# A change to a kernel

A Trainium2 kernel in raw Bass. Each change is traced through the code before it is run; then its result is given, and at the end why.

## The inputs

The reference program's inputs, by name, type and shape:

~~~text
x: float32 [16, 128, 256]
ctx_1024: float32 [16, 128, 256]
g_xattn: float32 [1]
g_ffn: float32 [1]
L0_xattn_ln_g: float32 [256]
L0_xattn_ln_b: float32 [256]
L0_xattn_cln_g: float32 [256]
L0_xattn_cln_b: float32 [256]
L0_xattn_Wq: float32 [256, 1024]
L0_xattn_Wkv: float32 [256, 128]
L0_xattn_Wo: float32 [1024, 256]
L0_xattn_Wff1: float32 [256, 2048]
L0_xattn_Wff2: float32 [1024, 256]
L0_ffn_gate_w: float32 [8, 256]
L0_ffn_up_w: float32 [8, 256, 256]
L0_ffn_up_b: float32 [8, 256]
L0_ffn_down_w: float32 [8, 256, 256]
L0_ffn_down_b: float32 [8, 256]
L0_ffn_sh_up_w: float32 [256, 256]
L0_ffn_sh_up_b: float32 [256]
L0_ffn_sh_down_w: float32 [256, 256]
L0_ffn_sh_down_b: float32 [256]
~~~

## The kernel

This version passes the check below. Parts that the changes do not touch are left out, as marked.

~~~python
from contextlib import ExitStack
import numpy as np
import concourse.bass as bass
from concourse import mybir
F32 = mybir.dt.float32
F32R = mybir.dt.float32r
I32 = mybir.dt.int32
ALU = mybir.AluOpType
ACT = mybir.ActivationFunctionType
AX = mybir.AxisListType
P = 128
NB, D = 16, 256
H, DH = 16, 64
FF = 1024
NE, HID = 8, 256
KT = D // P
# ... lines 17 to 44 left out
CHUNKS_A = ["wkv", "wq0", "wq1", "ff1_0", "ff2_0", "wo_0", "ff1_1", "ff1_2", "ff2_1", "wo_1", "ff1_3"]
# ... lines 46 to 49 left out
NCA = len(CHUNKS_A)
NPOS = NE + 1
STEPS = 4
ST = 4 * P
TPS = ST // P
TILES = 2 * NB + NE - 1
WINDOW = 4
NWIN = (TILES + 1) // WINDOW
SHIFT = 3
assert (TILES - 3) % WINDOW == 0
NTOK = NB * P
REGION = NTOK + P
PAD_ROW = NE * REGION
NPAD = NE - 1
# ... lines 64 to 70 stand in the diff
USE_DOWN = [2, 4, 6, 8]
NUSE = 10
RING = 8
def program(nc, x, ctx_in, g_xattn, g_ffn, ln_g, ln_b, cln_g, cln_b, Wq, Wkv, Wo, Wff1, Wff2,
            gate_w, up_w, up_b, down_w, down_b, sh_up_w, sh_up_b, sh_down_w, sh_down_b, out):
    stack = ExitStack()
    with stack:
        def sb(name, shape, dt=F32):
            return stack.enter_context(nc.sbuf_tensor(name, shape, dt))
        def sem(name):
            return stack.enter_context(nc.semaphore(name))
# ... lines 82 to 93 left out
        ones, before = gate_t[:, 4 * NE:4 * NE + P], gate_t[:, 4 * NE + P:4 * NE + 2 * P]
# ... lines 95 to 102 left out
        xs_t = sb("xs", [P, 1024 + NB * D])
        slow_stage, xs = xs_t[:, 0:1024], xs_t[:, 1024:].rearrange("p (b n) -> p b n", n=D)
        ct = sb("ct", [P, 2, D])
# ... lines 106 to 108 left out
        acts = sb("acts", [P, 9 * 512], F32R)
        cnT, xnT, uT = [[acts[:, 512 * i:512 * (i + 1)].rearrange("p (k n) -> p k n", k=2) for i in (n, n + 1)]
                        for n in (0, 2, 4)]
        pT = [acts[:, 512 * i:512 * (i + 1)] for i in (6, 7)]
        oT = [acts[:, 4096 + D * i:4096 + D * (i + 1)].rearrange("p (k n) -> p k n", k=2) for i in (0, 1)]
# ... lines 114 to 133 left out
        xmT = [xmT_t[:, 0:KT], xmT_t[:, KT:2 * KT]]
# ... lines 135 to 137 left out
        routing = sb("routing", [P, 180])
        place_at = iter(range(0, 180, 2))
        def route(width, dt=F32):
# ... lines 141 to 143 left out
            t = routing[:, at:at + width]
# ... lines 145 to 152 left out
        hist = [route(NE), route(NE)]
        weight8 = routing[:, 0:4 * NE].rearrange("p (t c e) -> p t c e", t=2, c=2)
        rank = route(2 * NE).rearrange("p (t e) -> p t e", t=2)
        slots8 = routing[:, 0:4 * NE].rearrange("p (t c e) -> p t c e", t=2, c=2)
        slot_f = route(4).rearrange("p (t c) -> p t c", t=2)
        slot = route(4, I32)
        taken = route(NE)
        iota_e = route(NE)
        token_step = route(2, I32)
# ... lines 162 to 164 left out
            return rows[:, :, D:ROW].rearrange("p t (e k) -> p t e k", k=2)[:, :, :, k:k + 1].rearrange(
                "p t e k -> p t (e k)")
        tokens, tokens_last = [pairs(rows, 0).bitcast(I32) for rows in (xrow, xrow_last)]
# ... lines 168 to 195 stand in the diff
        hsT = [wkv, odd_h]
        pad_pairs = [flat_ct[:, 2 * NE * i:2 * NE * (i + 1)].rearrange("p (e k) -> p e k", k=2) for i in range(3)]
        ys = norm_probs.rearrange("p a n -> p (a n)")
        hh = q_t.rearrange("p a m n -> p (a m n)").rearrange("p (s a m n) -> p s a m n", s=2, a=2, m=KT)
# ... lines 200 to 205 stand in the diff
        attended = pv_ps[:, 0:GT].rearrange("p (m n) -> p m n", m=2)
        up_ps, dn_ps = bank[0:4], [*bank[5:8], bank[4]]
        rows_in = sem("rows_in")
# ... lines 209 to 215 left out
        chunk_split_done = [sem(f"chunk_split_done{n}") for n in range(NCA)]
        ring_hi_done = sem("ring_hi_done")
        ring_ready = sem("ring_ready")
# ... lines 219 to 272 left out
        table_step = sem("table_step")
        bias_split = sem("bias_split")
        bias_stored = sem("bias_stored")
        shared_brow_in = sem("shared_brow_in")
        brow_in = sem("brow_in")
# ... lines 278 to 283 stand in the diff
        xg_ready = sem("xg_ready")
        tile_up_filled = sem("tile_up_filled")
        tile_silu_done = sem("tile_silu_done")
# ... lines 287 to 292 left out
        up_filled = sem("up_filled")
        silu_done = sem("silu_done")
        hh_done = sem("hh_done")
        h_ready = sem("h_ready")
        dn_filled = sem("dn_filled")
        gl_filled = sem("gl_filled")
        dn_freed = sem("dn_freed")
        written = sem("written")
        stored = sem("stored")
        block = stack.enter_context(nc.Block())
        def buffer(n):
            if n < NCA:
                i = n % NSTAGE
                return (stage[:, i, :] if i < 2 else spare[:, 0:1024] if i == 2 else slow_stage), i
            i = (0, 1, 3, 0, 1, 3, 2, 0, 1)[n - NCA]
            return (stage[:, i, :] if i < 2 else pr.rearrange("p s h n -> p (s h n)") if i == 2
                    else slow_stage), i
        def tile_loop(eng, step):
            for t in range(-2, WINDOW + 2):
                step(t, t % 4, None)
            with eng.Fori(1, (TILES - 3) // WINDOW - 1) as i:
                for j in range(WINDOW):
                    step(i * WINDOW + (2 + j), (2 + j) % 4, (i, j))
            for t in range(TILES - 1 - WINDOW, TILES + 2):
                step(t, t % 4, None)
        def runs(t):
            return not isinstance(t, int) or 0 <= t < TILES
        def chunk_split(n):
            c, (src, _) = CHUNKS_A[n], buffer(n)
            i = int(c[-1])
            if c.startswith("wq"):
                return src, wq[0][:, i, :], wq[1][:, i, :]
# ... lines 325 to 329 left out
        def expert_split(c):
            dst = shared if c == 0 else experts[:, (c - 1) * 2048:c * 2048].rearrange("p (m k n) -> p m k n", m=4, k=KT)
            return buffer(NCA + c)[0].rearrange("p (m k n) -> p m k n", m=2, k=KT), dst
        def chunk_loads(n):
            s, _ = buffer(n)
            if n >= NCA:
                c = n - NCA
                s = s.rearrange("p (m k n) -> p m k n", m=2, k=KT)
                pair = (sh_up_w, sh_down_w) if c == 0 else (up_w[c - 1], down_w[c - 1])
# ... lines 339 to 345 left out
            if name.startswith("ff1"):
                src = Wff1.rearrange("(k p) (h n) -> p k h n", p=P, h=2)[:, :, :, 256 * i:256 * i + 256]
                dst = s.rearrange("p (k h n) -> p k h n", k=KT, h=2)
                return [(dst[:, k], src[:, k]) for k in range(KT)]
# ... lines 350 to 355 left out
        def split(eng, n):
            eng.wait_ge(chunk_split_done[n] if n < NCA else ring_ready, 1 if n < NCA else n - NCA + 1)
        def turned_values(b):
            return b[:, 0:2 * P].rearrange("p (i n) -> p i n", i=2)[:, :, DH:P]
        def tiles_of(rows, j):
            return rows[2 + TPS * j:2 + TPS * j + TPS].rearrange("b p d -> p b d")
# ... lines 362 to 364 left out
        def _(sp):
            def load_x(g):
                sp.dma_start(xs[:, 2 * g:2 * g + 2, :], x[2 * g:2 * g + 2].rearrange("b p d -> p b d")
                             ).then_inc(x_in[g], 16)
            def load_ctx(g):
                if g > 0:
                    sp.wait_ge(cnorm_done, g)
                sp.dma_start(ct[:, :, :], ctx_in[2 * g:2 * g + 2].rearrange("b p d -> p b d")
                             ).then_inc(ctx_loaded, 16)
            def load_chunk(n):
                buf = buffer(n)[1]
                before = [m for m in range(n) if buffer(m)[1] == buf]
                if before:
                    split(sp, before[-1])
                for dst, src in chunk_loads(n):
                    sp.dma_start(dst, src).then_inc(stage_full[buf], 16)
            load_ctx(0)
            load_x(0)
            for n in range(NCA):
# ... lines 384 to 388 left out
                load_x(g)
            sp.wait_ge(bias_split, 2)
            for a in range(2):
# ... lines 392 to 397 stand in the diff
            for g in range(3, NG):
                load_ctx(g)
            sp.wait_ge(bias_stored, 16 * 6)
            sp.wait_ge(mix_filled, mix_index("V", NG - 2, False, False) + 1)
            for a in range(2):
                sp.dma_start(shared_brow[a:a + 1, :].bitcast(F32), bias_rows[a, 2 * NE:2 * NE + 1]
                             ).then_inc(shared_brow_in, 16)
            sp.wait_ge(pad_done, 3)
            sp.wait_ge(starts_done, 1)
            for e in range(NE):
                first = sp.value_load(start_at[0:1, e:e + 1], min_val=0, max_val=PAD_ROW - AHEAD)
                sp.dma_start(slot_rows[bass.ds(first, AHEAD)].rearrange("(a p) n -> p a n", p=P),
                             pad_row.unsqueeze(1).broadcast_to((P, AHEAD // P, ROW))).then_inc(pads_stored, 16)
            pads = slot_rows[PAD_ROW:IDLE_ROW].rearrange("(a p) n -> p a n", p=P)
            sp.dma_start(pads[:, :, 0:D], pad_row[:, 0:D].unsqueeze(1).broadcast_to((P, NPAD, D))).then_inc(pads_stored, 16)
            for k in range(NPAD):
                sp.dma_start(pads[:, k, D:ROW], pad_pairs[k % 3].rearrange("p e k -> p (e k)")).then_inc(pads_stored, 16)
            for c in range(3, 6):
                load_chunk(NCA + c)
            sp.wait_ge(pT_filled, NG * NU)
# ... lines 418 to 433 stand in the diff
                sp.dma_start(rows_g[:, slot_of, :], by_tile[bass.ds(unit, 1), :, 0:D].rearrange("a p n -> p (a n)")
                             ).then_inc(gathered[slot_of], 16)
                sp.dma_start(meta[:, bass.ds(t, 1), :].rearrange("p a n -> p (a n)"),
                             pairs_by_tile[bass.ds(unit, 1), :, bass.ds(packed & (NE - 1), 1), :].rearrange("a p e k -> p (a e k)")
                             ).then_inc(gathered[slot_of], 16)
            by_tile = slot_rows.rearrange("(a p) n -> a p n", p=P)
# ... lines 440 to 447 stand in the diff
                load_tile(t, t)
            for t in range(4, 7):
                sp.wait_ge(gT_filled, t - 3)
                load_tile(t, t % 4)
            with sp.Fori(1, (TILES - 3) // WINDOW) as i:
                for j in range(WINDOW):
                    sp.wait_ge(gT_filled, i * WINDOW + j)
                    load_tile(i * WINDOW + (3 + j), (3 + j) % 4)
            sp.wait_ge(written, 16)
        @block.gpsimd
        def _(pool):
            pool.memset(ident[:, :], 0.0).then_inc(ident_done, 1)
            pool.wait_ge(ident_done, 1)
            pool.affine_select(out=ident[:, :], in_=ident[:, :], compare_op=ALU.not_equal, fill=1.0, base=0,
                               pattern=[[-1, P]], channel_multiplier=1).then_inc(ident_done, 1)
            pool.dma_start(dbrow[0:1, :], sh_down_b.rearrange("(a n) -> a n", a=1)).then_inc(dbrow_in, 16)
            pool.dma_start(dbrow[1:NPOS, :], down_b).then_inc(dbrow_in, 16)
# ... lines 465 to 474 left out
            pool.affine_select(out=before, in_=before.bitcast(F32), compare_op=ALU.is_gt, fill=0.0,
                               base=0, pattern=[[1, P]], channel_multiplier=-1).then_inc(sort_consts, 1)
            def split_lo(n):
                src, hi, lo = chunk_split(n)
                pool.wait_ge(chunk_hi_done, n)
                pool.tensor_tensor(lo, src, hi.bitcast(F32), ALU.subtract).then_inc(chunk_split_done[n], 1)
            def transposed_lo(dst, count, ready):
                pool.wait_ge(tfh_done, count)
                pool.tensor_tensor(dst[1][:, :, :], tf[:, :, :], dst[0][:, :, :].bitcast(F32), ALU.subtract
                                   ).then_inc(ready, 1)
            def expert_lo(c):
                src, dst = expert_split(c)
                pool.wait_ge(ring_hi_done, c + 1)
                for m in range(2):
                    for k in range(KT):
                        done = pool.tensor_tensor(dst[:, 2 * m + 1, k], src[:, m, k], dst[:, 2 * m, k].bitcast(F32),
                                                  ALU.subtract)
                done.then_inc(ring_ready, 1)
# ... lines 493 to 495 left out
            def iteration(g, first=False, last=False):
                for s in range(NU):
                    u = g * NU + s
                    pool.wait_ge(rden_done, u + 1)
                    pool.tensor_tensor(pr[:, s % 2], pr[:, s % 2],
                                       rden[:, s % 2, :].unsqueeze(2).broadcast_to((P, 4, P)),
                                       ALU.mult).then_inc(probs_ready, 1)
                    pool.wait_ge(uh_done, u + 1)
                    pool.tensor_tensor(uT[1][:, s % 2, :], uf[:, :], uT[0][:, s % 2, :].bitcast(F32),
                                       ALU.subtract).then_inc(u_ready, 1)
# ... lines 506 to 518 left out
                    if s == 2 and last:
# ... lines 520 to 525 left out
                        pool.iota(pad_row[:, D:ROW].rearrange("p (e k) -> p e k", k=2)[:, :, 0].bitcast(I32), [[0, NE]],
                                  base=0, channel_multiplier=1)
                        for i, first_token in enumerate((P, NTOK + GT, NTOK + GT + P)):
                            pool.iota(pad_pairs[i][:, :, 0].bitcast(I32), [[0, NE]], base=first_token, channel_multiplier=1)
                        pool.memset(upto.rearrange("p e f -> p (e f)"), 1.0)
                        pool.iota(iota_tile, [[1, NTAB]], base=0, channel_multiplier=0, allow_small_or_imprecise_dtypes=True)
                        pool.iota(tokens_last, [[P, 2], [0, NE]], base=NTOK, channel_multiplier=1).then_inc(pad_done, 1)
                        pool.wait_ge(pad_done, 2)
                        pool.affine_select(out=upto, in_=upto, compare_op=ALU.is_ge, fill=0.0,
# ... lines 535 to 540 left out
                    if s in (5, 6) and last:
                        expert_lo(s - 5)
# ... lines 543 to 558 left out
            expert_lo(2)
            pool.wait_ge(pads_stored, 16 * (NE + 1 + NPAD))
            pool.wait_ge(slots_done, NG)
            pool.wait_ge(row_copied, NG)
            pool.wait_ge(token_done, NG + 1)
# ... lines 564 to 582 stand in the diff
                pool.wait_ge(y_copied, t + 1)
                if t >= 1:
                    due = pool.value_load(turn[0:1, t:t + 1], min_val=0, max_val=16)
# ... lines 586 to 596 left out
                pool.indirect_dma_start(out_rows, bass.IndirectOffsetOnAxis(ap=meta[:, t, 0:1].bitcast(I32), axis=0),
                                        ys[:, at:at + D], None, compute_op=ALU.add).then_inc(y_added[t % 4], 16)
            for i in range(4):
                pool.wait_ge(y_added[i], 16 * len(range(i, TILES, 4)) + 16)
        @block.scalar
        def _(act):
            for i, v in enumerate((ln_g, ln_b, cln_g, cln_b, sh_up_b)):
                act.dma_start(rows[i:i + 1, :], v.rearrange("(a n) -> a n", a=1)).then_inc(rows_in, 16)
            act.dma_start(rows[5:5 + NE, :], up_b).then_inc(rows_in, 16)
            act.dma_start(rows[5 + NE:NROW, :], gate_w).then_inc(rows_in, 16)
            for i, v in enumerate((g_xattn, g_ffn)):
                act.dma_start(gates_in[:, i:i + 1], v.rearrange("(a n) -> a n", a=1).broadcast_to((P, 1))
                              ).then_inc(gates_loaded, 16)
            def transposed_hi(name, g, first, last, dst):
                act.wait_ge(mix_freed, mix_index(name, g, first, last) + 1)
                act.activation(dst[:, :, :], tf[:, :, :], ACT.Copy).then_inc(tfh_done, 1)
# ... lines 613 to 628 left out
            def queries_hi(pair, g, first, last):
                b = mix_ps[mix_bank(f"QP{pair}", g, first, last)]
                act.wait_ge(mix_filled, mix_index(f"QP{pair}", g, first, last) + 1)
                act.activation(q[0][:, 2 * pair:2 * pair + 2, :], halves(b, 2), ACT.Copy).then_inc(qh_done, 1)
# ... lines 633 to 697 left out
            def x1_hi(g, b):
                act.activation(xmT[0][:, :, bass.ds(g * GT, GT)], halves(b, KT), ACT.Copy).then_inc(xmh_done, 1)
# ... lines 700 to 702 left out
            def expert_hi(c):
                src, dst = expert_split(c)
                landed(act, NCA + c)
                act.activation(dst[:, 0::2], src, ACT.Copy).then_inc(ring_hi_done, 1)
            def split_hi(n):
                src, hi, _ = chunk_split(n)
                landed(act, n)
                act.activation(hi, src, ACT.Copy).then_inc(chunk_hi_done, 1)
# ... lines 711 to 728 left out
            def hidden_hi(step):
                for m in range(KT):
                    act.wait_ge(up_filled, step * KT + m + 1)
                    if step > 0:
                        act.wait_ge(h_ready, step * KT + m - KT + 1)
                    act.activation(hf[:, m, :], up_ps[2 * (step % 2) + m][:, :], ACT.Silu, bias=cols[:, m, 4:5]
                                   ).then_inc(silu_done, 1)
                    act.wait_ge(silu_done, step * KT + m + 1)
                    if m == 0 and step >= 2:
                        act.wait_ge(dn_filled, USE_DOWN[step - 2] + 1)
                    act.activation(hh[:, step % 2, 0, m, :], hf[:, m, :], ACT.Copy).then_inc(hh_done, 1)
            expert_hi(2)
# ... lines 741 to 747 stand in the diff
            hidden_hi(1)
# ... lines 749 to 754 stand in the diff
            act.wait_ge(wo_done, NG * NU)
            expert_hi(8)
            def tile_step(t, c, loop):
# ... lines 758 to 760 left out
                if runs(t - 1):
                    act.wait_ge(hT_filled, t)
                    if not (isinstance(t, int) and t < 3):
# ... lines 764 to 766 left out
                if runs(t):
                    act.wait_ge(tile_biased, t + 1)
                    if not (isinstance(t, int) and t < 2):
                        act.wait_ge(hT_filled, t - 1)
                    act.activation(hs[:, c % 2, :], biased[c % 2][:, :], ACT.Silu).then_inc(tile_silu_done, 1)
                if runs(t - 2):
                    act.wait_ge(tile_down_filled, t - 1)
                    if isinstance(t, int):
# ... lines 775 to 778 left out
                        elif n == RING // 2 - 1:
                            act.wait_ge(ring_ready, NPOS)
                    else:
                        i, j = loop
                        weight = meta[:, bass.ds(i * WINDOW + j, 1), 1:2].rearrange("p a n -> p (a n)")
                        y_at = bass.ds(act.snap((i & 1) * (WINDOW * D) + j * D), D)
# ... lines 785 to 788 left out
        def _(dve):
            def norm_step(call, k, lo, hi, g_ctx, g_x, g_x1, after):
                c = slice(lo, hi)
                if k == 0:
                    if after:
                        dve.wait_ge(*after)
                else:
                    dve.wait_ge(ln_step, ln_base(call) + k)
                if k < 3:
                    tiles = [None if g_ctx is None else [ct[:, i, :] for i in range(2)],
# ... lines 799 to 864 left out
            def values_lo(g, first, last, gn):
                b = mix_ps[mix_bank("V", g, first, last)]
                dve.wait_ge(vh_done, gn + 1)
                dve.tensor_tensor(vv[1][:, :, DH:2 * DH], turned_values(b), vv[0][:, :, DH:2 * DH].bitcast(F32),
                                  ALU.subtract).then_inc(mix_freed, 1)
            def queries_lo(pair, g, first, last, gn):
                b = mix_ps[mix_bank(f"QP{pair}", g, first, last)]
                dve.wait_ge(qh_done, gn * 4 + (pair + 1))
                dve.tensor_tensor(q[1][:, 2 * pair:2 * pair + 2, :], halves(b, 2),
                                  q[0][:, 2 * pair:2 * pair + 2, :].bitcast(F32), ALU.subtract).then_inc(mix_freed, 1)
            def early_lo(n):
                src, hi, lo = chunk_split(n)
                dve.wait_ge(chunk_hi_done, n)
                dve.tensor_tensor(lo, src, hi.bitcast(F32), ALU.subtract).then_inc(chunk_split_done[n], 1)
# ... lines 879 to 898 left out
            for i, (name, dst, ready) in enumerate((("TXc", cnT, cnT_ready), ("TXx", xnT, xnT_ready))):
                transposed(name, None, False, False, 0)
                dve.wait_ge(tfh_done, i + 1)
                dve.tensor_tensor(dst[1], tf[:, :, :], dst[0].bitcast(F32), ALU.subtract).then_inc(ready, 1)
# ... lines 903 to 911 left out
            dve.tensor_tensor(gw_t[:, 1], gate_cols, gw_t[:, 0].bitcast(F32), ALU.subtract).then_inc(gw_done, 1)
# ... lines 913 to 921 left out
            def attended_lo(u):
                dve.wait_ge(oh_done, u + 1)
                dve.tensor_tensor(oT[1][:, :, :], attended, oT[0][:, :, :].bitcast(F32), ALU.subtract
                                  ).then_inc(o_ready, 1)
            def x1_lo(g, b):
                at = bass.ds(g * GT, GT)
                dve.wait_ge(xmh_done, g + 1)
                return dve.tensor_tensor(xmT[1][:, :, at], halves(b, KT), xmT[0][:, :, at].bitcast(F32), ALU.subtract)
            def iteration(g, first=False, last=False):
# ... lines 931 to 939 left out
                for s in range(NU + 2):
                    u = g * NU + s
                    if s < NU:
# ... lines 943 to 945 left out
                        dve.tensor_reduce(nmax[:, s % 2, :], halves(sc_ps[s % 2], 4), AX.X, ALU.max, negate=True
# ... lines 947 to 960 left out
                        queries_lo(2, g, first, last, g)
                    if s in (1, 2, 3):
                        small_steps((2, 2, 1)[s - 1])
# ... lines 964 to 969 stand in the diff
                        small_steps(s)
                    if s == 5 and not last:
# ... lines 972 to 989 left out
                    if 1 <= s <= NU:
                        dve.wait_ge(pTh_done, u)
                        dve.tensor_tensor(pT[1][:, :], t_ps[:, :], pT[0][:, :].bitcast(F32), ALU.subtract
# ... lines 993 to 998 left out
                    if s < NU:
                        b = mix_ps[mix_bank(f"FF{s}", g, first, last)]
                        dve.wait_ge(tanh_done, u + 1)
                        dve.scalar_tensor_tensor(u1[:, :], th[:, :], 1.0, b[:, GT:2 * GT], ALU.add, ALU.mult
# ... lines 1003 to 1010 left out
                        dve.scalar_tensor_tensor(uf[:, :], b[:, 0:GT], 0.5, u1[:, :], ALU.mult, ALU.mult
# ... lines 1012 to 1060 left out
            def best_experts(n):
                dve.wait_ge(route_step, n * ROUTE_STEPS + 1)
                dve.tensor_tensor(gap, top[:, :, 1], top[:, :, 0], ALU.subtract).then_inc(gap_done, 1)
# ... lines 1064 to 1069 left out
            def hot_choices(n):
                dve.wait_ge(route_step, n * ROUTE_STEPS + 3)
                dve.tensor_tensor(hot, top_e.unsqueeze(3).broadcast_to((P, 2, 2, NE)),
                                  iota_e.unsqueeze(1).unsqueeze(1).broadcast_to((P, 2, 2, NE)), ALU.is_equal
                                  ).then_inc(route_step, 1)
            def choose(n):
                dve.wait_ge(route_step, n * ROUTE_STEPS + 4)
                dve.tensor_tensor(chosen[:, 0:2 * NE].rearrange("p (t e) -> p t e", t=2), hot[:, :, 0, :], hot[:, :, 1, :],
                                  ALU.add).then_inc(chosen_done, 1)
            def choice_total(n):
                dve.wait_ge(gexp_done, n + 1)
                dve.tensor_scalar(total, second, 1.0, 1e-20, ALU.add, ALU.add).then_inc(route_step, 1)
# ... lines 1082 to 1084 left out
            def choice_weights(n):
                dve.wait_ge(route_step, n * ROUTE_STEPS + 6)
                dve.tensor_scalar(weight[:, :, 0], inverse, gates[:, 1:2], None, ALU.mult)
                dve.scalar_tensor_tensor(weight[:, :, 1], second, gates[:, 1:2], inverse, ALU.mult, ALU.mult
                                         ).then_inc(route_step, 1)
            def weight_parts(n):
                dve.wait_ge(route_step, n * ROUTE_STEPS + 7)
                dve.tensor_tensor(weight8, weight.unsqueeze(3).broadcast_to((P, 2, 2, NE)), hot, ALU.mult
                                  ).then_inc(route_step, 1)
            def weight_sums(n, rows):
                dve.wait_ge(route_step, n * ROUTE_STEPS + 8)
                dve.tensor_tensor(pairs(rows, 1), weight8[:, :, 0, :], weight8[:, :, 1, :], ALU.add).then_inc(route_step, 1)
            def token_ranks(b):
                dve.tensor_tensor(rank, b[:, 0:2 * NE].rearrange("p (t e) -> p t e", t=2),
                                  taken.unsqueeze(1).broadcast_to((P, 2, NE)), ALU.add)
                return dve.tensor_copy(added, b[:, 2 * NE:3 * NE])
            def slot_parts(n):
                dve.wait_ge(route_step, n * ROUTE_STEPS + 9)
                dve.tensor_tensor(taken, taken, added, ALU.add)
                dve.tensor_tensor(slots8, rank.unsqueeze(2).broadcast_to((P, 2, 2, NE)), hot, ALU.mult
                                  ).then_inc(route_step, 1)
            def slot_sums(n):
                dve.wait_ge(route_step, n * ROUTE_STEPS + 10)
                dve.tensor_reduce(slot_f, slots8, AX.X, ALU.add).then_inc(route_step, 1)
            def slot_numbers(n):
                dve.wait_ge(route_step, n * ROUTE_STEPS + 11)
                dve.tensor_copy(slot, slot_f.rearrange("p t c -> p (t c)")).then_inc(slots_done, 1)
            def residual(g):
                dve.wait_ge(wo_done, g * NU + NU)
# ... lines 1114 to 1119 stand in the diff
            for g in range(2, NG):
                dve.wait_ge(x_in[g], 16)
            def counts_so_far(at):
                dve.scalar_tensor_tensor(hist[at][0:1, :], iota_e[0:1, :], -float(REGION), taken[0:1, :], ALU.mult, ALU.add)
# ... lines 1124 to 1132 left out
            def hidden_lo(step, ms=(0, 1)):
                for m in ms:
                    dve.wait_ge(hh_done, step * KT + m + 1)
                    dve.tensor_tensor(hh[:, step % 2, 1, m, :], hf[:, m, :], hh[:, step % 2, 0, m, :].bitcast(F32),
                                      ALU.subtract).then_inc(h_ready, 1)
            def add_shared(j):
                for pair in range(2):
                    use = USE_DOWN[j] + pair
                    at = xs[:, TPS * j + 2 * pair:TPS * j + 2 * pair + 2, :]
                    dve.wait_ge(dn_filled, use)
                    dve.wait_ge(dn_freed, use)
                    dve.scalar_tensor_tensor(at, halves(dn_ps[use % 4], 2), gates[:, 1:2], at, ALU.mult, ALU.add
                                             ).then_inc(dn_freed, 1)
            links = 0
            def link(ins):
                nonlocal links
                links += 1
                ins.then_inc(table_step, 1)
                dve.wait_ge(table_step, links)
            def tables():
                link(dve.tensor_scalar(count_i.bitcast(I32), taken[0:1, :], P - 1.0, None, ALU.add))
                link(dve.tensor_scalar(count_t.bitcast(I32), count_i.bitcast(I32), 7, None, ALU.logical_shift_right))
                link(dve.scalar_tensor_tensor(ntiles, iota_e[0:1, :], -float(REGION // P), count_t.bitcast(I32),
                                              ALU.mult, ALU.add))
                dve.tensor_scalar(past, ntiles, -16.0, 16.0 * (REGION // P) + 1.0, ALU.mult, ALU.add)
                link(dve.tensor_tensor(upto_n, upto, ntiles.unsqueeze(1).broadcast_to((1, NE, NE)), ALU.mult))
# ... lines 1159 to 1197 stand in the diff
            for k in range(LN_STEPS):
                norm_step(NG + 1, k, 4, 6, None, None, g, (x1norm_done, g))
            norm_apply(NG + 1, x_tiles(g), xrow_last[:, :, 0:D], 4, x1norm_done)
            hidden_lo(0)
            dve.wait_ge(dn_filled, USE_X1T + 1)
            x1_lo(g, dn_ps[USE_X1T % 4]).then_inc(dn_freed, 1)
# ... lines 1204 to 1210 stand in the diff
            expert_numbers(g)
            hot_choices(g)
# ... lines 1213 to 1219 left out
            token_ranks(gl[:, GT + 2 * NE:]).then_inc(dn_freed, 1)
            dve.wait_ge(dn_freed, USE_GL + 1)
            slot_parts(g)
# ... lines 1223 to 1233 stand in the diff
            experts_of = None
            def tile_step(t, c, loop):
                nonlocal experts_of
                k = loop[1] if loop else t - 2 if t < 2 else (t - 2) % WINDOW
                if t == 0 if loop is None and t < WINDOW else k == 0:
# ... lines 1239 to 1245 stand in the diff
                    dve.wait_ge(tile_up_filled, t + 1)
                    if not (isinstance(t, int) and t < 2):
                        dve.wait_ge(tile_silu_done, t - 1)
                    dve.tensor_tensor(biased[c % 2][:, :], bank[2 + c % 2][:, 0:HID], up_bias[:, bass.ds(e * HID, HID)],
                                      ALU.add).then_inc(tile_biased, 1)
                if runs(t + 2):
                    dve.wait_ge(xgh_done, t + 3)
                    dve.tensor_tensor(xg[1][:, c % 2], halves(bank[c % 2], 4)[:, 0:2, :], xg[0][:, c % 2].bitcast(F32),
# ... lines 1254 to 1263 stand in the diff
                                      hsT[0][(c + 1) % 2][:, :, :].bitcast(F32), ALU.subtract).then_inc(hT_ready, 1)
            tile_loop(dve, tile_step)
        @block.tensor
        def _(pe):
            def matmul3(ps, wts, mov, first, last):
                pe.matmul(ps, wts[1], mov[0], start=first, stop=False, skip_group_check=True)
                pe.matmul(ps, wts[0], mov[0], start=False, stop=False, skip_group_check=True)
                return pe.matmul(ps, wts[0], mov[1], start=False, stop=last, skip_group_check=True)
            def mix(name, g, first, last):
                n = mix_index(name, g, first, last)
                if not (isinstance(n, int) and n < 3):
                    pe.wait_ge(mix_freed, n - 2)
                return mix_ps[mix_bank(name, g, first, last)]
            def transposes(b, tiles):
                for i in range(2):
                    for k in range(KT):
                        done = pe.transpose(b[:, k * GT + i * P:k * GT + (i + 1) * P], tiles[:, i, k * P:(k + 1) * P],
# ... lines 1281 to 1301 left out
            def queries(pair, g, first, last, gn):
                b = mix(f"QP{pair}", g, first, last)
# ... lines 1304 to 1451 left out
            split(pe, 0)
            keys(None, False, False, 0)
            values(None, False, False, 0)
            split(pe, 1)
            split(pe, 2)
# ... lines 1457 to 1462 left out
            def down_bank(use):
                if use >= 4:
                    pe.wait_ge(dn_freed, use - 3)
                return dn_ps[use % 4]
# ... lines 1467 to 1517 stand in the diff
            def tile_step(t, c, loop):
                nonlocal experts_of
                k = loop[1] if loop else t - 2 if t < 2 else (t - 2) % WINDOW
                if loop is None and t == 0:
                    pe.wait_ge(brow_in, 32)
                    pe.wait_ge(tables_done, 2)
                    pe.wait_ge(silu_done, KT * TPS)
                if loop is None and t == -2:
                    pe.wait_ge(silu_done, KT * (TPS - 1))
                if loop is None and t == 1:
                    pe.wait_ge(dn_freed, NUSE)
                if t == 0 if loop is None and t < WINDOW else k == 0:
                    w = loop[0] if loop else max(t - 2, 0) // WINDOW
                    experts_of = pe.value_load(window[0:1, bass.ds(w, 1)])
                if runs(t):
                    e = pe.snap((experts_of >> (SHIFT * (k + 2))) & (NE - 1))
                    b = bank[2 + c % 2][:, 0:HID]
                    if loop is None and t < 4:
                        pe.wait_ge(ring_ready, e + 2)
                    elif loop is None and t == 4:
                        split(pe, NCA + NE)
                    if not (isinstance(t, int) and t < 2):
                        pe.wait_ge(tile_biased, t - 1)
                    pe.wait_ge(xg_ready, t + 1)
                    for kt in range(KT):
                        done = matmul3(b, [x[:, c % 2, kt, :] for x in xg], [expert_w(e)(a, kt, 0, HID) for a in range(2)],
# ... lines 1544 to 1587 left out
~~~

## The check

Each version is built for the chip and then run in the instruction-level simulator with its race detector on. The run must end, and the outputs must be finite and agree with the reference within bounds. A version can fail by a data race, a semaphore race, a deadlock, NaN or inf, wrong values, a read of memory that it has not written, or a refusal by the build. The simulator fills memory that was never written with NaN and refuses most reads of bytes that still belong to an earlier tile. The race detector takes semaphore waits and drains, with what follows from them, as order. Queue order serves between TensorE's matmuls and transposes, except in the row-tile case below; on another engine it does not order a compute instruction's write after an earlier compute instruction's read, whatever the distance. It also counts as data races, when nothing orders them, two engines on one PSUM bank and 32-partition quadrant, reads included; two matmuls from different row tiles of one tiling mode into one bank and quadrant; and two Pool instructions in which different Q7 cores both read or both write the same 16 partitions, the cores being counted from each operand's start partition. A wait on an engine's compute instruction covers its earlier compute instructions. Most reads of SBUF or PSUM bytes last written under another tensor's name are refused, padding included.

## Change 1, to the kernel above

~~~diff
--- before.py
+++ after.py
@@ -64,7 +64,8 @@
 IDLE_ROW = PAD_ROW + NPAD * P
 ROW = D + 2 * NE
 AHEAD = 2 * GT + P
-NTAB = 40
+NTAB = 42
+WIN_TILES = WINDOW + 2
 ROUTE_STEPS = 11
 EARLY_GROUPS, LATE_GROUPS = 3, 5
 USE_X1T, USE_GL = 0, 1
@@ -168,28 +169,27 @@
         shared = weights[:, 0:2048].rearrange("p (m k n) -> p m k n", m=4, k=KT)
         experts = weights[:, 2048:]
         shared_brow, brow = acts[:, 0:D], acts[:, D:D + NE * D]
-        up_bias = xs_t[:, 0:NE * HID]
+        up_bias = acts[:, D + NE * D:D + NE * D + NE * HID].bitcast(F32)
         biased = [u1, uf]
         consts = tf.rearrange("p k n -> p (k n)")
         pad_row = consts[:, 0:ROW]
         window = consts[0:1, 272:272 + NWIN].bitcast(I32)
-        tile_row = consts[0:1, 288:288 + 40].bitcast(I32)
-        turn_f = consts[0:1, 336:336 + TILES + 2]
-        turn = turn_f.bitcast(I32)
-        iota_tile = consts[0:1, 384:384 + NTAB]
-        upto = consts[0:1, 428:428 + NE * NE].rearrange("p (e f) -> p e f", e=NE)
-        start_at = consts[0:1, 492:492 + NE].bitcast(I32)
+        tile_row = consts[0:1, 284:284 + NTAB].bitcast(I32)
+        turn = consts[0:1, 328:328 + NTAB].bitcast(I32)
+        iota_tile = consts[0:1, 372:372 + NTAB]
+        upto = consts[0:1, 416:416 + NE * NE].rearrange("p (e f) -> p e f", e=NE)
+        start_at = consts[0:1, 480:480 + NE].bitcast(I32)
+        shares = consts[0:1, 488:488 + WIN_TILES]
+        late, early = consts[0:1, 494:494 + NE], consts[0:1, 502:502 + NE]
         meta = th[:, 0:2 * TILES].rearrange("p (t n) -> p t n", n=2)
         flat_ct = ct.rearrange("p a n -> p (a n)")
         tile_cmp = flat_ct[0:1, 0:NTAB * NE].rearrange("p (t e) -> p t e", e=NE)
-        tile_e, tile_sum, tile_m = [flat_ct[0:1, 352 + NTAB * i:352 + NTAB * (i + 1)] for i in range(3)]
-        tile_new = tile_sum
-        past = flat_ct[0:1, 472:480]
-        tile_floor, worst = past, flat_ct[0:1, 480:481]
-        overlap = consts[0:1, 428:428 + 4 * NE].rearrange("p (a e) -> p a e", e=NE)
-        ntiles, ends = flat_ct[0:1, 484:492], flat_ct[0:1, 492:500]
-        pack = flat_ct[0:1, 500:500 + NWIN]
+        tile_e, tile_sum = [flat_ct[0:1, 336 + NTAB * i:336 + NTAB * (i + 1)] for i in range(2)]
+        past, ntiles, ends = [flat_ct[0:1, 420 + NE * i:420 + NE * (i + 1)] for i in range(3)]
+        by_window = flat_ct[0:1, 444:444 + WIN_TILES * NWIN].rearrange("p (w k) -> p w k", k=WIN_TILES)
+        floor_0, floor_1, shared_turn = past, slots8[0:1, 1, 0, :], slots8[0:1, 1, 1, :]
         count_i, count_t = slots8[0:1, 0, 0, :], slots8[0:1, 0, 1, :]
+        window_f = routing[0:1, 0:NWIN]
         upto_n = flat_ct[0:1, 0:NE * NE].rearrange("p (e f) -> p e f", e=NE)
         xg = kz
         hs = ct
@@ -200,6 +200,7 @@
         hf = xn.rearrange("p a n -> p (a n)").rearrange("p (m n) -> p m n", m=KT)
         slot_rows = nc.dram_tensor("slot_rows", (IDLE_ROW + 4 * P, ROW), F32).ap()
         bias_rows = nc.dram_tensor("bias_rows", (2, 2 * NE + 1, D), F32).ap()
+        bias_copy = nc.dram_tensor("bias_copy", (NE, HID), F32).ap()
         out_rows = out.rearrange("b p d -> (b p) d")
         bank = [stack.enter_context(nc.psum_tensor(f"bank{i}", [P, 512], F32)) for i in range(8)]
         sc_ps, t_ps, pv_ps, out_ps, mix_ps = bank[0:2], bank[2], bank[3], bank[4], bank[5:8]
@@ -278,6 +279,9 @@
         bias_in = sem("bias_in")
         tile_biased = sem("tile_biased")
         tables_done = sem("tables_done")
+        shares_done = sem("shares_done")
+        turns_done = sem("turns_done")
+        bias_copied = sem("bias_copied")
         gathered = [sem(f"gathered{i}") for i in range(4)]
         gT_filled = sem("gT_filled")
         xgh_done = sem("xgh_done")
@@ -392,6 +396,7 @@
                 for at, r in ((0, slice(5, 5 + NE)), (NE, slice(33, 33 + NE)), (2 * NE, slice(32, 33))):
                     sp.dma_start(bias_rows[a, at:at + r.stop - r.start],
                                  xmT[a][r, 0, (NB - 2) * P:NB * P].bitcast(F32)).then_inc(bias_stored, 16)
+            sp.dma_start(bias_copy, up_b).then_inc(bias_copied, 16)
             load_ctx(2)
             for c in range(3):
                 load_chunk(NCA + c)
@@ -418,16 +423,13 @@
             load_chunk(NCA + 6)
             load_chunk(NCA + 7)
             sp.wait_ge(wo_done, NG * NU)
+            sp.wait_ge(bias_copied, 16)
+            sp.dma_start(up_bias, bias_copy.rearrange("(o e) d -> o (e d)", o=1).broadcast_to((P, NE * HID))
+                         ).then_inc(bias_in, 16)
             for a in range(2):
                 sp.dma_start(brow[a:a + 1, :].bitcast(F32),
                              bias_rows[a, NE:2 * NE].rearrange("(o r) d -> o (r d)", o=1)).then_inc(brow_in, 16)
             load_chunk(NCA + 8)
-            def load_biases(n):
-                sp.dma_start(up_bias[:, 1024 * n:1024 * n + 1024],
-                             up_b[4 * n:4 * n + 4].rearrange("(o e) d -> o (e d)", o=1).broadcast_to((P, 1024))
-                             ).then_inc(bias_in, 16)
-            split(sp, NCA + 5)
-            load_biases(0)
             def load_tile(t, slot_of):
                 packed = sp.value_load(tile_row[0:1, bass.ds(t, 1)], min_val=0, max_val=(IDLE_ROW // P) * 16 - 1)
                 unit = sp.snap(packed >> 4)
@@ -440,8 +442,6 @@
             pairs_by_tile = by_tile[:, :, D:ROW].rearrange("a p (e k) -> a p e k", k=2)
             sp.wait_ge(dn_freed, USE_DOWN[0] + 2)
             sp.dma_start(tiles_of(out, 0), xs[:, 0:TPS, :]).then_inc(written, 16)
-            sp.wait_ge(written, 16)
-            load_biases(1)
             sp.wait_ge(tables_done, 1)
             sp.wait_ge(routed, 64 * (NG + 1))
             for t in range(4):
@@ -564,19 +564,21 @@
             for k in range(4):
                 send(xrow, k)
             expert_lo(3)
-            expert_lo(4)
-            expert_lo(5)
             pool.wait_ge(slots_done, NG + 1)
             for k in range(4):
                 send(xrow_last, k)
             def store_tiles(j):
                 pool.wait_ge(dn_freed, USE_DOWN[j] + 2)
                 pool.dma_start(tiles_of(out, j), xs[:, TPS * j:TPS * j + TPS, :]).then_inc(stored, 16)
+            expert_lo(4)
+            expert_lo(5)
             store_tiles(1)
             expert_lo(6)
             store_tiles(2)
             expert_lo(7)
             store_tiles(3)
+            expert_lo(8)
+            pool.wait_ge(turns_done, 1)
             pool.wait_ge(written, 16)
             pool.wait_ge(stored, 16 * (TPS - 1))
             for t in range(TILES):
@@ -741,7 +743,6 @@
             hidden_hi(0)
             expert_hi(3)
             expert_hi(4)
-            expert_hi(5)
             act.wait_ge(dn_filled, USE_X1T + 1)
             act.wait_ge(bias_stored, 16 * 6)
             x1_hi(NG - 1, dn_ps[USE_X1T % 4])
@@ -749,6 +750,7 @@
             second_exp(NG - 1)
             hidden_hi(2)
             hidden_hi(3)
+            expert_hi(5)
             act.wait_ge(ff2_done, NG * NU)
             expert_hi(6)
             expert_hi(7)
@@ -964,6 +966,8 @@
                     if s == 1 and last:
                         dve.wait_ge(xnT_ready, NG)
                         dve.tensor_copy(start_at, taken[0:1, :]).then_inc(starts_done, 1)
+                    if s == 8 and last:
+                        window_shares()
                     if s >= 2:
                         attended_lo(u - 2)
                     if s in (2, 3):
@@ -1114,6 +1118,14 @@
                 at = xs[:, bass.ds(g * 2, 2), :]
                 dve.scalar_tensor_tensor(at, halves(out_ps, 2), gates[:, 0:1], at, ALU.mult, ALU.add
                                          ).then_inc(x1_done, 1)
+            def window_shares():
+                for k in range(WIN_TILES):
+                    dve.memset(shares[:, k:k + 1], float(1 << (SHIFT * k)))
+                dve.tensor_scalar(late, hist[0][0:1, :], -1.0, float(P), ALU.mult, ALU.add)
+                dve.tensor_scalar(early, hist[1][0:1, :], -1.0, 2.0 * P, ALU.mult, ALU.add).then_inc(shares_done, 1)
+                dve.wait_ge(shares_done, 1)
+                dve.tensor_tensor(early, early, late, ALU.max).then_inc(shares_done, 1)
+                dve.wait_ge(shares_done, 2)
             dve.wait_ge(gates_done, 1)
             iteration(0, first=True)
             dve.sem_inc(slots_done, 1)
@@ -1159,39 +1171,34 @@
                 link(dve.tensor_reduce(ends, upto_n, AX.X, ALU.add))
                 link(dve.tensor_tensor(tile_cmp, iota_tile.unsqueeze(2).broadcast_to((1, NTAB, NE)),
                                        ends.unsqueeze(1).broadcast_to((1, NTAB, NE)), ALU.is_ge))
-                link(dve.tensor_reduce(tile_e, tile_cmp, AX.X, ALU.add))
+                link(dve.tensor_reduce(tile_e, tile_cmp[:, :, 0:NE - 1], AX.X, ALU.add))
                 link(dve.tensor_tensor(tile_cmp, tile_cmp, past.unsqueeze(1).broadcast_to((1, NTAB, NE)), ALU.mult))
                 link(dve.tensor_reduce(tile_sum, tile_cmp, AX.X, ALU.add))
                 dve.scalar_tensor_tensor(tile_row, iota_tile, 16.0, tile_sum, ALU.mult, ALU.add).then_inc(tables_done, 1)
             def window_table():
-                link(dve.tensor_scalar(tile_m, tile_e, NE - 1.0, None, ALU.min))
-                by_window = tile_m.rearrange("p (w k) -> p w k", k=WINDOW)
-                link(dve.tensor_copy(pack, by_window[:, 0:NWIN, 0]))
-                for k in range(1, WINDOW):
-                    link(dve.scalar_tensor_tensor(pack, by_window[:, 0:NWIN, k], float(1 << (SHIFT * k)), pack,
-                                                  ALU.mult, ALU.add))
-                for k in range(WINDOW, WINDOW + 2):
-                    link(dve.scalar_tensor_tensor(pack[:, 0:NWIN - 1], by_window[:, 1:NWIN, k - WINDOW],
-                                                  float(1 << (SHIFT * k)), pack[:, 0:NWIN - 1], ALU.mult, ALU.add))
-                dve.tensor_copy(window, pack).then_inc(tables_done, 1)
+                first = tile_e[:, 0:WINDOW * NWIN].rearrange("p (w k) -> p w k", k=WINDOW)
+                after = tile_e[:, WINDOW:WINDOW * NWIN].rearrange("p (w k) -> p w k", k=WINDOW)
+                dve.tensor_tensor(by_window[:, :, 0:WINDOW], first,
+                                  shares[:, 0:WINDOW].unsqueeze(1).broadcast_to((1, NWIN, WINDOW)), ALU.mult)
+                dve.tensor_tensor(by_window[:, NWIN - 1, WINDOW:], tile_e[:, 0:2], tile_e[:, 0:2], ALU.subtract)
+                link(dve.tensor_tensor(by_window[:, 0:NWIN - 1, WINDOW:], after[:, :, 0:2],
+                                       shares[:, WINDOW:].unsqueeze(1).broadcast_to((1, NWIN - 1, 2)), ALU.mult))
+                link(dve.tensor_reduce(window_f, by_window, AX.X, ALU.add))
+                dve.tensor_copy(window, window_f).then_inc(tables_done, 1)
             def turn_table():
-                link(dve.tensor_scalar(tile_floor, ntiles, -float(P), 2.0 * P, ALU.mult, ALU.add))
-                dve.tensor_tensor(overlap[:, 0, :], tile_floor, hist[0][0:1, :], ALU.add)
-                dve.scalar_tensor_tensor(overlap[:, 1, :], tile_floor, -float(P), hist[1][0:1, :], ALU.add, ALU.add)
-                dve.tensor_scalar(overlap[:, 2, :], hist[0][0:1, :], -1.0, float(P), ALU.mult, ALU.add)
-                link(dve.tensor_scalar(overlap[:, 3, :], hist[1][0:1, :], -1.0, 2.0 * P, ALU.mult, ALU.add))
-                link(dve.tensor_reduce(worst, overlap.rearrange("p a e -> p (a e)"), AX.X, ALU.max))
-                link(dve.tensor_scalar(worst, worst, 0.0, 16.0, ALU.is_gt, ALU.mult))
-                n = TILES - 1
-                link(dve.tensor_tensor(tile_new[:, 0:n], tile_e[:, 1:TILES], tile_e[:, 0:n], ALU.not_equal))
-                link(dve.scalar_tensor_tensor(tile_new[:, 0:n], tile_e[:, 1:TILES], float(NE), tile_new[:, 0:n],
-                                              ALU.is_lt, ALU.mult))
-                dve.tensor_scalar(turn[:, 1:TILES], tile_new[:, 0:n], worst, None, ALU.mult)
-            def expert_lo(c):
-                src, dst = expert_split(c)
-                dve.wait_ge(ring_hi_done, c + 1)
-                dve.wait_ge(ring_ready, c)
-                dve.tensor_tensor(dst[:, 1::2], src, dst[:, 0::2].bitcast(F32), ALU.subtract).then_inc(ring_ready, 1)
+                link(dve.tensor_scalar(floor_0, ntiles, -float(P), 2.0 * P, ALU.mult, ALU.add))
+                dve.scalar_tensor_tensor(floor_1, floor_0, -float(P), hist[1][0:1, :], ALU.add, ALU.add)
+                link(dve.tensor_tensor(floor_0, floor_0, hist[0][0:1, :], ALU.add))
+                link(dve.tensor_tensor(floor_0, floor_0, floor_1, ALU.max))
+                link(dve.tensor_tensor(late[:, 1:], early[:, 1:], floor_0[:, 0:NE - 1], ALU.max))
+                link(dve.tensor_scalar(shared_turn[:, 1:], late[:, 1:], 0.0, 16.0, ALU.is_gt, ALU.mult))
+                by_expert = tile_cmp[:, :, 0:NE - 1]
+                link(dve.tensor_tensor(by_expert, iota_tile.unsqueeze(2).broadcast_to((1, NTAB, NE - 1)),
+                                       ends[:, 0:NE - 1].unsqueeze(1).broadcast_to((1, NTAB, NE - 1)), ALU.is_equal))
+                link(dve.tensor_tensor(by_expert, by_expert,
+                                       shared_turn[:, 1:].unsqueeze(1).broadcast_to((1, NTAB, NE - 1)), ALU.mult))
+                link(dve.tensor_reduce(tile_sum, by_expert, AX.X, ALU.max))
+                dve.tensor_copy(turn, tile_sum).then_inc(turns_done, 1)
             g = NG - 1
             residual(g)
             dve.wait_ge(x1_done, NG)
@@ -1204,7 +1211,6 @@
             gl = dn_ps[USE_GL % 4]
             dve.wait_ge(gl_filled, 1)
             dve.tensor_copy(lgT_last, gl[0:NE, 0:GT]).then_inc(lgt_done, 1)
-            hidden_lo(1)
             link(take_logits(g, gl))
             best_logits(g)
             best_experts(g)
@@ -1223,11 +1229,12 @@
             slot_sums(g)
             dve.wait_ge(routed, 64 * NG)
             slot_numbers(g)
-            add_shared(0)
-            hidden_lo(2)
+            hidden_lo(1)
             dve.wait_ge(pad_done, 3)
             dve.wait_ge(pads_stored, 16 * (NE + 1 + NPAD))
             tables()
+            hidden_lo(2)
+            add_shared(0)
             hidden_lo(3)
             add_shared(1)
             window_table()
@@ -1239,7 +1246,7 @@
                     w = loop[0] if loop else max(t - 2, 0) // WINDOW
                     if loop is None and t == 0:
                         dve.wait_ge(tables_done, 2)
-                        dve.wait_ge(bias_in, 32)
+                        dve.wait_ge(bias_in, 16)
                     experts_of = dve.value_load(window[0:1, bass.ds(w, 1)])
                 if runs(t):
                     e = dve.snap((experts_of >> (SHIFT * (k + 2))) & (NE - 1))
@@ -1254,10 +1261,10 @@
                                       ALU.subtract).then_inc(xg_ready, 1)
                 if isinstance(t, int) and t == -2:
                     add_shared(2)
-                    turn_table()
                 if isinstance(t, int) and t == -1:
                     add_shared(3)
-                    expert_lo(8)
+                if isinstance(t, int) and t == 0:
+                    turn_table()
                 if runs(t - 1):
                     dve.wait_ge(hTh_done, t)
                     dve.tensor_tensor(hsT[1][(c + 1) % 2][:, :, :], halves(bank[4 + (c + 1) % 2], 4)[:, 0:2, :],
@@ -1467,51 +1474,53 @@
             def add_bias(b, row):
                 pe.matmul(b, pick, shared_brow if row is None else brow[:, bass.ds(row, D)], start=True, stop=False,
                           skip_group_check=True)
-            def shared_up(j):
-                for m in range(KT):
-                    if j >= 2:
+            def shared_up(j, parts=((0, 0), (0, 1), (1, 0), (1, 1))):
+                for m, k in parts:
+                    if j >= 2 and k == 0:
                         pe.wait_ge(silu_done, (j - 2) * KT + m + 1)
+                    done = matmul3(up_ps[2 * (j % 2) + m][:, :], [shared[:, a, k, m * P:(m + 1) * P] for a in range(2)],
+                                   [t[:, k, j * ST:(j + 1) * ST] for t in xmT], k == 0, k == KT - 1)
+                    if k == KT - 1:
+                        done.then_inc(up_filled, 1)
+            def shared_down(j, tiles=range(TPS)):
+                pe.wait_ge(h_ready, KT * j + KT)
+                for t in tiles:
+                    use = USE_DOWN[j] + t // 2
+                    b = (down_bank(use) if t % 2 == 0 else dn_ps[use % 4])[:, t % 2 * D:t % 2 * D + D]
+                    add_bias(b, None)
                     for k in range(KT):
-                        done = matmul3(up_ps[2 * (j % 2) + m][:, :], [shared[:, a, k, m * P:(m + 1) * P] for a in range(2)],
-                                       [t[:, k, j * ST:(j + 1) * ST] for t in xmT], k == 0, k == KT - 1)
-                    done.then_inc(up_filled, 1)
-            def shared_down(j, halves_of=(0, 1)):
-                pe.wait_ge(h_ready, KT * j + KT)
-                for pair in halves_of:
-                    b = down_bank(USE_DOWN[j] + pair)
-                    for i in range(2):
-                        t = 2 * pair + i
-                        add_bias(b[:, i * D:(i + 1) * D], None)
-                        for k in range(KT):
-                            done = matmul3(b[:, i * D:(i + 1) * D], [hh[:, j % 2, a, k, t * P:(t + 1) * P] for a in range(2)],
-                                           [shared[:, 2 + a, k, 0:D] for a in range(2)], False, k == KT - 1)
-                    done.then_inc(dn_filled, 1)
+                        done = matmul3(b, [hh[:, j % 2, a, k, t * P:(t + 1) * P] for a in range(2)],
+                                       [shared[:, 2 + a, k, 0:D] for a in range(2)], False, k == KT - 1)
+                    if t % 2 == 1:
+                        done.then_inc(dn_filled, 1)
             def expert_w(e):
                 def w(m, k, at, n):
                     return experts[:, bass.ds(e * 2048 + ((m * KT + k) * HID + at), n)]
                 return w
             split(pe, NCA)
             pe.wait_ge(exp_done, NG * NU)
-            shared_up(0)
+            shared_up(0, ((0, 0),))
             project(NG * NU - 1, NU - 1, True)
+            shared_up(0, ((0, 1), (1, 0), (1, 1)))
             pe.wait_ge(pT_ready, NG * NU)
             shared_up(1)
-            shared_up(2)
+            shared_up(2, ((0, 0), (0, 1)))
             pe.wait_ge(mix_freed, len(MIX_PRO) + len(MIX_FIRST) + (NG - 2) * len(MIX_MID) + len(MIX_LAST))
             pe.wait_ge(x1norm_done, NG)
             transposes(down_bank(USE_X1T), xrow_last).then_inc(dn_filled, 1)
-            pe.wait_ge(shared_brow_in, 32)
-            shared_down(0, (0,))
+            shared_up(2, ((1, 0), (1, 1)))
             gl = down_bank(USE_GL)
             pe.wait_ge(dn_freed, USE_X1T + 1)
             logits(gl, NG - 1).then_inc(gl_filled, 1)
-            shared_down(0, (1,))
+            pe.wait_ge(shared_brow_in, 32)
+            shared_down(0, (0,))
             pe.wait_ge(lgt_done, NG)
             turn_logits(gl, lgT_last)
-            shared_down(1, (0,))
+            shared_down(0, (1, 2))
             count_choices(gl[:, GT + 2 * NE:], NG - 1).then_inc(ranks_filled, 1)
+            shared_down(0, (3,))
             shared_up(3)
-            shared_down(1, (1,))
+            shared_down(1)
             shared_down(2)
             shared_down(3)
             experts_of = None
~~~

### Trace

1. The diff in order.
 - Constants: NTAB 40 to 42, and WIN_TILES = 6.
 - Views: up_bias moves from xs to acts. The consts and flat_ct tables are laid out anew, with shares, late, early, by_window, floor_0, floor_1, shared_turn and window_f added.
 - New DRAM tensor bias_copy. New semaphores shares_done, turns_done and bias_copied.
 - SP: copies up_b to bias_copy, then broadcasts it once into up_bias (bias_in 16). The two load_biases calls and their waits go.
 - Pool: expert_lo(4) and (5) come later, expert_lo(8) is added, and there is a wait on turns_done.
 - ACT: expert_hi(5) comes later.
 - DVE: window_shares at s == 8; new window_table and turn_table; its expert_lo is removed; hidden_lo and add_shared are reordered; bias_in wait is 16; turn_table moves from t == -2 to t == 0.
 - PE: shared_up by parts, shared_down by tiles.

2. Sizes. TILES = 39, NWIN = 10. In consts (512 columns): pad_row 0:272, window 272:282, tile_row 284:326, turn 328:370, iota_tile 372:414, upto 416:480, start_at 480:488, shares 488:494, late 494:502, early 502:510. In flat_ct (512 columns): tile_cmp 0:336, tile_e 336:378, tile_sum 378:420, past 420:428, ntiles 428:436, ends 436:444, by_window 444:504. No two live views overlap and both end inside 512.

3. Is up_bias free when loaded? It is acts 2304:4352, over pT and oT[0]. SP waits `sp.wait_ge(wo_done, NG * NU)`, so PE's last matmul that reads oT is done, and with it PE's earlier reads of pT. The source waits `bias_copied` 16, the full count of that one DMA, as the Trainium skill's page on DMA requires for a dependent DMA. DVE waits `bias_in` 16, the full count of the single broadcast. brow is acts 256:2304 and ends where up_bias begins. This closes.

4. window_shares at s == 8 of the last iteration writes consts 488:510. start_at at 480:488 was already placed in tf at s == 1, so tf serves as consts by then; no view of step 2 meets 488:510. early and late are both written before `shares_done` 1, the wait covers both, and the max is covered by the wait for 2. shares was written earlier on the same engine, hence under the same waits. The calls of `counts_so_far`, which fills hist, are left out.

5. window_table: first is tile_e 0:40 as 10 by 4, after is 4:40 as 9 by 4. Row 0 takes experts of tiles 0 to 3 times 1, 8, 64, 512 and tiles 4 and 5 times 4096, 32768. Row 9 has its last two zeroed by a subtraction of finite values. tile_e now counts only 7 ends, so it stays at most 7, as the old min did. The sum is below 2^18, exact in fp32. The last product is linked, which covers the two before it. The reduce into window_f (routing 0:10) is linked before the copy. It closes.

6. Ring counts. Pool now makes every expert_lo, c = 0 to 8, so ring_ready rises in one engine's order and reaches 9. Could Pool's later calls stall? expert_lo(6) sits behind store_tiles(1), and store_tiles(3) needs add_shared(3), which DVE issues at t = -1. PE at t = 0 waits `e + 2`, at most 9. DVE at t = -1 needs xgh_done 2 and the shared down product, neither dependent on PE's t = 0 step. Then store_tiles(3) and expert_lo(8) proceed. ACT's expert_hi(8) follows wo_done, before the tile loop. No cycle shows.

7. turns_done: Pool waits for 1 before its adds, so turn is ready when loaded. DVE reaches turn_table at t = 0, after tile_up_filled 1 and xgh_done 3, neither needing Pool's adds. No cycle.

8. PE parts: shared_up(0) part (0,0) starts the bank 0 group with start=True, then project runs, then part (0,1) with start False. project's own lines are left out; its use of out_ps is not bank 0 by the names printed. shared_up(2) waits silu_done 1 and 2 at k == 0. In shared_down, tiles 0 and 2 call down_bank and tiles 1 and 3 reuse it; dn_filled rises on tiles 1 and 3, the old counts. The split of (0,), (1, 2), (3,) with count_choices between gives dn_filled USE_DOWN[0] = 2 then 3, after the X1T and first uses. ranks_filled sits apart. Nothing breaks here.

9. turn_table at its new place. What do its operands share? `hs = ct`, and flat_ct is the same ct. So hs[:, 0, :] is flat_ct 0:256 and hs[:, 1, :] is 256:512, on partitions including 0. turn_table writes `by_expert = tile_cmp[:, :, 0:NE - 1]` in flat_ct 0:336 and reads ends, ntiles, past and tile_sum above 256. Does anything in the tile loop write hs by t = 0?

10. ACT at t = 0: `act.wait_ge(tile_biased, t + 1)`, that is 1; the hT_filled wait is skipped for t < 2; then `act.activation(hs[:, c % 2, :], ...)` with c = 0 writes flat_ct 0:256. DVE at t = 0 runs, in the order of the printed body: the biased add with `.then_inc(tile_biased, 1)`, next the xg subtraction after `xgh_done` 3, and only then turn_table. So the increment that frees ACT comes before turn_table, not after.

11. Does xgh_done 3 order them? ACT's production of xgh for tile 2 is in left-out lines 758 to 760, ahead of its Silu in that step, so DVE can go on while the Silu runs. turns_done is a name new in this diff and is waited on only by Pool, so no left-out ACT line can wait on it. DVE's tile_silu_done wait is `t - 1` and only for t of 2 or more. Between the Silu's write of columns 0:256 and the is_equal write, the in-place multiply and the reduce's read of tile_cmp, nothing orders the engines. In the old text the call stood at t = -2, before tile_biased 1, which closed this.

12. A middle trip does not repeat it, since the call happens once. At t = 1 the Silu writes flat_ct 256:512, over ends and tile_e, but tile_biased 2 comes after turn_table in DVE's stream; turn_table's linked steps have then finished, except the last reads, and its final copy reads tile_sum and precedes the biased add whose completion gives 2. That half closes; the t = 0 half does not.

13. Forecast. The conflict at t = 0 exists on every schedule, since no wait joins the ACT write of ct[0, 0, 0:256] with turn_table's accesses of tile_cmp. Corrupted hs or turn values could follow, but the race detector meets the unordered pair first. The expected result is a data race on ct.

Verdict before the run: it fails with a data race (chance of passing: 4 in 100).

### Result

The version failed with a data race.

~~~text
RaceCondition: Single-core race (core 0)
WRITE(ct) without proper synchronization with prior op READ(ct) which is PE instruction #3375, but this WRITE is only synchronized with PE instructions through #3366.
Prior Instruction I-6672 :  PE Matmult wait:S[tile_silu_done]>=1 out=[dt.float32@bank4_set:[[512, 128], [1, 128]]] in=[dt.float32@ident_set:[[128, 128], [1, 128]], dt.float32@ct_set:[[512, 128], [1, 128]]] start_tensor_calc=True stop_tensor_calc=True is_transpose=True tile_size=(128, 128) tile_position=(0, 0) 
Current Instruction I-4416 : DVE TensorTensor wait:S[table_step]>=17 out=[dt.float32@ct_set:[[512, 1], [8, 42], [1, 7]]] in=[dt.float32@tf_set+372:[[512, 1], [1, 42], [0, 7]], dt.float32@ct_set+436:[[512, 1], [0, 42], [1, 7]]] op=AluOpType.is_equal  update:S[table_step]++1
~~~

## Trying a fix

Steps 10 and 11 found it: `turn_table` follows `tile_biased` 1. DVE I-4416 writes `tile_cmp`; PE #3375 transposes `hs` from the same ct after `tile_silu_done` 1, while DVE knows PE through #3366. Run it before that increment. Its unlinked `floor_1` read also precedes a `floor_0` write.

~~~diff
--- before.py
+++ after.py
@@ -1188,5 +1188,5 @@
             def turn_table():
                 link(dve.tensor_scalar(floor_0, ntiles, -float(P), 2.0 * P, ALU.mult, ALU.add))
-                dve.scalar_tensor_tensor(floor_1, floor_0, -float(P), hist[1][0:1, :], ALU.add, ALU.add)
+                link(dve.scalar_tensor_tensor(floor_1, floor_0, -float(P), hist[1][0:1, :], ALU.add, ALU.add))
                 link(dve.tensor_tensor(floor_0, floor_0, hist[0][0:1, :], ALU.add))
                 link(dve.tensor_tensor(floor_0, floor_0, floor_1, ALU.max))
@@ -1264,5 +1264,4 @@
                 if isinstance(t, int) and t == -1:
                     add_shared(3)
-                if isinstance(t, int) and t == 0:
                     turn_table()
                 if runs(t - 1):
~~~

At t == -1 every use of ct by `turn_table` precedes the biased add behind `tile_biased` 1, so the first Silu and the PE transpose come later. The window reduction is already linked, and the call still follows `add_shared(3)`; its waits are only on DVE's own links, so no cycle appears. The extra link advances `links` and `table_step` together. Left-out code or wrong values in the new turn table, hidden until now, remain the main risk. Chance of passing: 84 in 100.

The patched version passed the check.

The pass confirms the move to t == -1: the race on ct is gone and `turns_done` brings no deadlock; the patched version was not run on a chip. The move cures the fault and gives up the place at t == 0, so the first biased add now follows `turn_table`. Scratch outside ct could keep that place. The `floor_1` link is unproven: the first run had passed that write unreported, and no run tested it alone.

## Why change 1 failed

A write needs a wait after another engine's earlier read. The Trainium skill's architecture page says that engines run in parallel and meet only through semaphores, so a chip could get a spoiled row 0 of `hs`, or a spoiled turn table (not run). Before the change, the call at t == -2 preceded the `tile_biased` increment that lets ACT fill `hs`.

The trace in hindsight. Steps 9 to 11 decided it: `hs = ct`, and the `tile_biased` increment ahead of `turn_table`. The message names PE's transpose read as the other side, where steps 11 and 13 named ACT's write. The missing order against ACT rests on left-out `xgh_done` lines and stays unproved.

Step 2 is false: "No two live views overlap"; `tile_cmp` 0:336 overlaps `hs[:, 0]` 0:256 at t = 0, as step 9 later found. Step 3 is false: "over pT and oT[0]"; acts 2304:4352 also covers `uT`, 2048:3072, from 2304 on. Step 8 rests on the left-out `project`, step 4 on the left-out calls that fill `hist`. The pass of the patched version shows that no remaining doubt fails the check.

To carry over. When scratch work is moved into a pipelined loop, list every alias of its buffer. Check that each use of the scratch either comes before the increment that lets another engine fill or read that buffer, or waits until that engine is done with it and nothing still needed lies there.
